# A change to a kernel

A Trainium2 kernel in raw Bass. Each change is traced through the code before it is run; then its result is given, and at the end why.

## The inputs

The reference program's inputs, by name, type and shape:

~~~text
x: float32 [4, 1024, 256]
ctx_768: float32 [4, 64, 192]
mask_BxS2_bk0: bool [4, 64]
L0_attn_W_charge: float32 [1, 256]
L0_attn_b_charge: float32 [1]
L0_attn_W_shell: float32 [64, 256]
L0_attn_b_shell: float32 [64]
L0_attn_omega: float32 [32, 64]
L0_attn_rff_bias: float32 [32]
L0_attn_W_combine: float32 [64, 320]
L0_attn_W_v: float32 [256, 256]
L0_attn_b_v: float32 [256]
L0_attn_W_out: float32 [256, 256]
L0_attn_b_out: float32 [256]
L0_attn_log_temp: float32 []
L0_xattn_W_q: float32 [256, 512]
L0_xattn_W_k: float32 [192, 512]
L0_xattn_W_v: float32 [192, 512]
L0_xattn_W_o: float32 [512, 256]
L0_xattn_b_o: float32 [256]
L0_ffn_Wr: float32 [256, 8]
L0_ffn_br: float32 [8]
L0_ffn_W1: float32 [8, 256, 1024]
L0_ffn_b1: float32 [8, 1024]
L0_ffn_W2: float32 [8, 1024, 256]
L0_ffn_b2: float32 [8, 256]
L1_attn_w_q: float32 [16, 64, 256]
L1_attn_w_k: float32 [16, 64, 256]
L1_attn_w_v: float32 [16, 64, 256]
L1_attn_w_o: float32 [256, 1024]
L1_xattn_Wq: float32 [256, 256]
L1_xattn_bq: float32 [256]
L1_xattn_Wkv: float32 [512, 192]
L1_xattn_bkv: float32 [512]
L1_xattn_Wo: float32 [256, 256]
L1_xattn_bo: float32 [256]
L1_ffn_w_gate: float32 [1024, 256]
L1_ffn_w_up: float32 [1024, 256]
L1_ffn_w_down: float32 [256, 1024]
~~~

## The kernel

This version passes the check below. Parts that the changes do not touch are left out, as marked.

~~~python
from contextlib import ExitStack
import math
import concourse.bass as bass
from concourse import mybir
P = 128
B, T, D = 4, 1024, 256
NT = T // P
DC = D // P
HALF = 512
CTX, CK = 192, 64
SHELL, RFF, ORDERS, COMB = 64, 32, 5, 64
FF = 1024
FC = FF // P
EXPERTS = 8
XH0, XD0 = 8, 64
XH1, XD1 = 16, 16
# ... lines 17 to 22 stand in the diff
TWO_PI_HI = 6.28125
TWO_PI_LO = 2.0 * math.pi - 6.28125
PI_BELOW = 3.1415925
EPS = 1e-5
F32 = mybir.dt.float32
F32R = mybir.dt.float32r
BF16 = mybir.dt.bfloat16
F16 = mybir.dt.float16
# ... lines 31 to 38 left out
def decoder_kernel(nc, a, out):
    ctx = ExitStack()
    with ctx:
        def sb(name, shape, dt=F32, stack=ctx):
            return stack.enter_context(nc.sbuf_tensor(name, shape, dt))
        def sem(name):
            return ctx.enter_context(nc.semaphore(name))
# ... lines 46 to 48 left out
        xTh = sb("xTh", [P, DC, T], F32R)
        xTl = sb("xTl", [P, DC, T], F32R)
        idf = sb("idf", [P, P])
# ... lines 52 to 88 left out
        br = sb("br", [1, EXPERTS])
# ... lines 90 to 96 left out
        nv = sb("nv", [P, NT])
        nt1 = sb("nt1", [P, NT])
        ctxT = sb("ctxT", [P, 2, CK])
        mrow4 = sb("mrow4", [1, CK // 4], I32)
        mrow = sb("mrow", [1, XH0 * CK], BF16)
        sums = sb("sums", [P, 4])
# ... lines 103 to 108 stand in the diff
                made = {n: phase.enter_context(nc.sbuf_tensor(n, s, d)) for n, s, d in names_shapes}
            return made
        S = arena([
            ("s_wsh", [P, DC, 66], F32), ("s_om", [SHELL, P], F32), ("s_wc", [SHELL, ORDERS, COMB], F32),
            ("s_wv", [P, DC, D], F32), ("s_wo", [P, DC, D], F32), ("s_bv", [P, DC], F32), ("s_bo", [P, D], F32),
            ("s_bvb", [P, DC, P], F32), ("s_lt", [P, 1], F32), ("s_t", [P, 4], F32),
            ("s_iota", [P, T], I32), ("s_dist", [P, T], F32),
            ("s_g", [P, 2048], F32), ("s_u", [P, 2048], F32), ("s_d", [P, 2048], F32),
            ("s_q", [P, 2048], F32), ("s_abs", [P, 4], F32), ("s_i8", [P, 8], F32)])
        A = arena([
            ("a_sh", [P, NT, 66], F32), ("a_sq", [P, NT, SHELL], F32), ("a_ss", [P, NT], F32),
            ("a_rn", [P, NT], F32), ("a_shn", [P, NT, P], F32),
            ("a_shTh", [SHELL, T], F32R), ("a_shTl", [SHELL, T], F32R),
            ("a_p", [SHELL, T], F32), ("a_k", [SHELL, T], F32), ("a_r", [SHELL, T], F32), ("a_phs", [SHELL, T], F32),
            ("a_phh", [SHELL, T], F32R), ("a_phl", [SHELL, T], F32R),
            ("a_y", [P, NT, ORDERS * COMB], F32), ("a_acc", [P, NT, COMB], F32), ("a_phi", [P, NT, P], F32),
            ("a_q", [P, NT], F32), ("a_v", [P, NT, D], F32),
            ("a_qs", [P, T], F32R), ("a_k1", [P, T], F32R), ("a_k2", [P, T], F32R),
            ("a_sm", [P, 2, T], F32), ("a_pe", [P, 2, T], F32), ("a_pt", [P, 2, T], F32)])
        X = arena([
            ("c_kT", [P, 4, CK], F32), ("c_vT", [P, 4, CK], F32),
            ("c_kB", [P, 4, P], F32), ("c_vB", [P, 4, P], F32), ("c_kC", [P, 2, HALF], F32), ("c_vC", [P, 2, HALF], F32),
# ... lines 131 to 136 left out
        M = arena([
# ... lines 138 to 141 left out
            ("m_h", [P, 2, HALF], F32),
            ("m_hh", [P, FC, HALF], F32R), ("m_hl", [P, FC, HALF], F32R)])
        L = arena([
            ("l_w", [P, 3, DC, P], F32), ("l_wh", [P, 3, DC, P], F32R), ("l_wl", [P, 3, DC, P], F32R),
            ("l_q0", [P, T], F32R), ("l_q1", [P, T], F32R),
# ... lines 147 to 153 stand in the diff
            ("g_t", [P, NT, D], F32), ("g_xq", [P, NT, D], BF16), ("g_xT", [P, DC, T], BF16),
            ("g_g", [P, 2, FF], F32), ("g_h", [P, 2, FF], F32), ("g_r", [P, 2, FF], F32), ("g_hq", [P, 2, FF], BF16),
            ("g_hT", [P, 2, FF], BF16), ("g_hm", [P, NT], F32), ("g_hs", [P, NT], F32), ("g_hi", [P, NT], F32)])
        s_w = sem("s_w")
        s_wq = sem("s_wq")
        s_qa = sem("s_qa")
        s_qs = sem("s_qs")
        s_gc = sem("s_gc")
        s_sa = sem("s_sa")
        s_sv = sem("s_sv")
        s_sp = sem("s_sp")
        s_xin = sem("s_xin")
        s_ctx = sem("s_ctx")
        s_xu = sem("s_xu")
        s_xb = sem("s_xb")
        s_out = sem("s_out")
        s_used = sem("s_used")
        s_xn = sem("s_xn")
        s_tr = sem("s_tr")
        s_hi = sem("s_hi")
        s_lo = sem("s_lo")
# ... lines 175 to 178 left out
        def f32(ap):
            return ap.bitcast(F32)
# ... lines 181 to 197 left out
        def ln_step(v, b, n, src, k):
# ... lines 199 to 203 left out
            else:
                v.wait_ge(s_xu, b * (NPH * NT) + (n - 1) * NT + k + 1)
# ... lines 206 to 209 left out
            lo = min(group)
# ... lines 211 to 216 left out
            for t in group:
                v.tensor_scalar(xn[:, t, :], src[:, t, :], ag[:, t, 0:1], rsd[:, t:t + 1],
                                ALU.subtract, ALU.mult).then_inc(s_xn, 1)
# ... lines 220 to 223 left out
        def ln_pe(pe, b, n, groups=range(NG)):
            for g in groups:
                pe.wait_ge(s_xn, b * (NPH * NT) + n * NT + 2 * g + 2)
# ... lines 227 to 235 left out
        def ln_group(n, g):
            bank = ps[:, 6 + g % 2, :].rearrange("p (c t) -> p c t", c=DC)
            first = min(ln_order(n)[2 * g:2 * g + 2])
# ... lines 239 to 269 left out
        def att_pe(pe, at, bl, base, q, k1, k2, val, hooks={}):
# ... lines 271 to 303 left out
            def pv(k):
# ... lines 305 to 326 left out
        def att_a(s, at, bl, base, src, hooks={}):
            n_bl = len(bl)
            def exp(k):
# ... lines 330 to 335 left out
                ins = s.activation(at.pe_[:, k % 2, 0:n], src(k)[:, 0:n], ACT.Exp, bias=nmax[:, k % 2:k % 2 + 1],
                                   accum_out=sums[:, k % 2:k % 2 + 1])
# ... lines 338 to 442 left out
                last.then_inc(a_sem["pt"], 1)
            pe.wait_ge(a_sem["qs"], b * 2 + 2)
# ... lines 445 to 449 left out
        def a_a(s, b):
# ... lines 451 to 467 left out
            for t in range(NT):
                s.wait_ge(a_sem["y"], b * NT + t + 1)
                s.copy(A["a_y"][:, t, :], ps[:, Y_BANKS[t % 4], 0:ORDERS * COMB]).then_inc(a_sem["ya"], 1)
            for g in range(2):
                cols = slice(g * HALF, (g + 1) * HALF)
                s.wait_ge(a_sem["pt"], b * 2 + g + 1)
                s.copy(A["a_k1"][:, cols], ps[:, 4 + g, :]).then_inc(a_sem["k1"], 1)
            s.wait_ge(a_sem["k1"], b * 2 + 2)
            s.copy(A["a_qs"][0:64, :], f32(A["a_k1"][0:64, :])).then_inc(a_sem["qs"], 1)
# ... lines 477 to 479 left out
        def a_v(v, b):
# ... lines 481 to 495 left out
            for g in range(2):
                cols = slice(g * HALF, (g + 1) * HALF)
                v.wait_ge(a_sem["sth"], b * 2 + g + 1)
                v.tensor_tensor(A["a_shTl"][:, cols], ps[0:SHELL, 4 + g, :], f32(A["a_shTh"][:, cols]),
                                ALU.subtract).then_inc(a_sem["stl"], 1)
# ... lines 501 to 515 left out
            for g in range(2):
                cols = slice(g * HALF, (g + 1) * HALF)
                v.wait_ge(a_sem["phh"], b * 2 + g + 1)
                v.tensor_tensor(A["a_phl"][:, cols], A["a_phs"][:, cols], f32(A["a_phh"][:, cols]), ALU.subtract).then_inc(a_sem["ph"], 1)
# ... lines 520 to 530 left out
            for g in range(2):
                cols = slice(g * HALF, (g + 1) * HALF)
                v.wait_ge(a_sem["k1"], b * 2 + g + 1)
                v.tensor_tensor(A["a_k2"][:, cols], ps[:, 4 + g, :], f32(A["a_k1"][:, cols]), ALU.subtract)
            v.drain()
            v.tensor_copy(A["a_qs"][64:128, :], f32(A["a_k2"][64:128, :])).then_inc(a_sem["qs"], 1)
# ... lines 537 to 540 left out
            def rows_scaled(k, i, n):
                v.tensor_tensor(A["a_sm"][:, k % 2, 0:n], banks_of(k)[:, 0:n], decay[:, T - n:T], ALU.mult).then_inc(AT0.s["soft"], 1)
                v.wait_ge(AT0.s["soft"], b * len(bl0) + k + 1)
                return A["a_sm"][:, k % 2, 0:n]
            def finish(k, h, i, o, r):
                v.scalar_tensor_tensor(out=x[:, i, :], in0=o, scalar=r, in1=x[:, i, :], op0=ALU.mult, op1=ALU.add).then_inc(s_xu, 1)
# ... lines 547 to 550 left out
        class Cross:
            def __init__(self, name, n, heads, hd, kv_bank, m_bank, u_bank):
                self.n, self.h, self.hd = n, heads, hd
                self.kv_bank, self.m_bank, self.u_bank = kv_bank, m_bank, u_bank
                self.hpc = P // hd
                self.nc_ = heads // self.hpc
                self.W = heads * CK
# ... lines 558 to 565 stand in the diff
            if cr is C0:
                return x0_wq, x0_wk, x0_wv, x0_wo, X["c_kB"], X["c_vB"], blk0
            return x1_wq, x1_wk, x1_wv, x1_wo, X["c_kC"], X["c_vC"], blk1
        def x_pe_kv(pe, cr, b):
            _, wk, wv, _, _, _, _ = cross_w(cr)
# ... lines 571 to 576 left out
            last.then_inc(cr.s["kv"], 1)
        def x_pe_m(pe, cr, b):
            wq, _, _, _, kB, _, _ = cross_w(cr)
            q = cr.s
            pe.wait_ge(q["bd"], b * 2 + 2)
            cw = cr.hpc * CK
            for dc in range(DC):
                for c in range(cr.nc_):
                    col = c * cw
                    o = ps[:, cr.m_bank + dc * cr.nb + col // HALF, col % HALF:col % HALF + cw]
                    last = pe.matmul(o, wq[:, c, dc * P:(dc + 1) * P], kB[:, c, 0:cw], start=True, stop=True)
            last.then_inc(q["m"], 1)
        def x_pe_bias(pe, cr, b):
            _, _, _, _, kB, _, _ = cross_w(cr)
            for c in range(2):
                last = pe.matmul(ps[:, c, :], x1_bqb[:, c, :], kB[:, c, :], start=True, stop=True)
            last.then_inc(cr.s["br"], 1)
        def x_pe_u(pe, cr, b):
            _, _, _, wo, _, vB, _ = cross_w(cr)
# ... lines 596 to 607 left out
        def x_a_m(s, cr, b):
# ... lines 609 to 611 left out
            s.activation(X["c_mh"][:, :, 0:cr.W], x_m_ps(cr), ACT.Copy, scale=sc).then_inc(q["mh"], 1)
            if cr is C1:
                s.wait_ge(q["br"], b + 1)
                s.activation(X["c_bh"][:], ps[:, 0:2, :].rearrange("p a w -> p (a w)"), ACT.Copy, scale=sc).then_inc(q["bh"], 1)
        def x_a_u(s, cr, b):
            s.wait_ge(cr.s["u"], b + 1)
            s.copy(x_u_sb(cr, "c_uh"), x_u_ps(cr)).then_inc(cr.s["uh"], 1)
        def x_kv_ps(cr, j):
            return ps[:, cr.kv_bank + j, 0:cr.nc_ * CK].rearrange("p (c k) -> p c k", k=CK)
        def x_diagonal(eng, cr, b):
            _, _, _, _, kB, vB, blk = cross_w(cr)
            for src, dst in ((X["c_kT"], kB), (X["c_vT"], vB)):
# ... lines 624 to 627 left out
                last.then_inc(cr.s["bd"], 1)
        def x_v_kv(v, cr, b):
            v.wait_ge(cr.s["kv"], b + 1)
# ... lines 631 to 635 left out
        def x_a_kv(s, cr, b):
            s.wait_ge(cr.s["kv"], b + 1)
            s.copy(X["c_kT"][:, 0:cr.nc_, :], x_kv_ps(cr, 0)).then_inc(cr.s["kvT"], 1)
            s.copy(X["c_vT"][:, 0:cr.nc_, :], x_kv_ps(cr, 1)).then_inc(cr.s["kvT"], 1)
        def x_v_m(v, cr, b):
            q = cr.s
            sc = float(cr.hd) ** -0.5
            v.wait_ge(q["mh"], b + 1)
# ... lines 644 to 646 left out
            last.then_inc(q["ml"], 1)
        def x_v_bias(v, cr, b):
            q = cr.s
            sc = float(cr.hd) ** -0.5
            if cr is C1:
                v.wait_ge(q["bh"], b + 1)
# ... lines 653 to 670 left out
        def x_pe(pe, cr, b):
# ... lines 672 to 695 left out
            def pv(t):
# ... lines 697 to 716 left out
        def x_a(s, cr, b):
            q = cr.s
            nb4 = cr.pairs // 4
            def exp(t):
# ... lines 721 to 786 left out
        m_sem = {k: sem(f"m_{k}") for k in
                 ("mean", "meanv", "sc", "idx", "w1a", "w1", "w2", "w1h", "w1l", "w2h", "w2l", "up", "h", "hh", "hl", "dn", "seen")}
        def m_pe(pe, b):
# ... lines 790 to 805 left out
            for hf in range(2):
                cols = slice(hf * HALF, (hf + 1) * HALF)
                for f in range(FC):
                    n = hf * FC + f
                    if n >= 4:
                        pe.wait_ge(m_sem["h"], b * 2 * FC + n - 3)
                    o = ps[:, n % 4, :]
                    fs = slice(f * P, (f + 1) * P)
                    if hf == 0 and f % (FC // 2) == 0:
                        pe.wait_ge(m_sem["w1l"], b * 2 + 2 * f // FC + 1)
                    for c in range(DC):
                        last = mm3(pe, o, M["m_w1h"][:, c, fs], M["m_w1l"][:, c, fs], xTh[:, c, cols], xTl[:, c, cols], c == 0, c == DC - 1)
                    last.then_inc(m_sem["up"], 1)
                if hf == 0:
                    pe.wait_ge(m_sem["w2l"], b + 1)
                pe.wait_ge(m_sem["hl"], b * 2 * FC + (hf + 1) * FC)
                for t in range(4):
                    n = hf * 4 + t
                    if n >= 2:
                        pe.wait_ge(s_xu, b * (NPH * NT) + 2 * NT + n - 1)
# ... lines 826 to 830 left out
                    last.then_inc(m_sem["dn"], 1)
        def m_a(s, b):
            ln_a(s, b, 2)
            for f in range(2):
                if f == 0:
                    s.wait_ge(m_sem["w1a"], b * 16 + 16)
                else:
                    s.wait_ge(m_sem["w1"], b * 48 + 48)
                s.copy(M["m_w1h"][:, :, f * HALF:(f + 1) * HALF], M["m_w1"][:, :, f * HALF:(f + 1) * HALF]).then_inc(m_sem["w1h"], 1)
            s.wait_ge(m_sem["w2"], b * 16 + 16)
            s.copy(M["m_w2h"][:], M["m_w2"][:]).then_inc(m_sem["w2h"], 1)
            for n in range(2 * FC):
                s.wait_ge(m_sem["up"], b * 2 * FC + n + 1)
                if n >= 2:
                    s.wait_ge(m_sem["hl"], b * 2 * FC + n - 1)
                s.activation(M["m_h"][:, n % 2, :], ps[:, n % 4, :], ACT.Relu, bias=M["m_b1"][:, n % FC:n % FC + 1]).then_inc(m_sem["h"], 1)
        def m_v(v, b):
            v.wait_ge(m_sem["mean"], b + 1)
            v.tensor_scalar(M["m_mean"][:], ps[:, 0:2, 0], 1.0 / T, None, ALU.mult).then_inc(m_sem["meanv"], 1)
            v.wait_ge(m_sem["sc"], b + 1)
# ... lines 851 to 854 left out
            v.max_index(M["m_idx"][:], M["m_top"][:], M["m_sc"][:]).then_inc(m_sem["idx"], 1)
            ln_lo(v, b, 2)
            for f in range(2):
                cols = slice(f * HALF, (f + 1) * HALF)
                v.wait_ge(m_sem["w1h"], b * 2 + f + 1)
                v.tensor_tensor(M["m_w1l"][:, :, cols], M["m_w1"][:, :, cols], f32(M["m_w1h"][:, :, cols]), ALU.subtract).then_inc(m_sem["w1l"], 1)
            v.wait_ge(m_sem["w2h"], b + 1)
            v.tensor_tensor(M["m_w2l"][:], M["m_w2"][:], f32(M["m_w2h"][:]), ALU.subtract).then_inc(m_sem["w2l"], 1)
            v.wait_ge(s_xb, b * 4 + 3)
            for n in range(2 * FC):
                v.wait_ge(m_sem["h"], b * 2 * FC + n + 1)
                if n == FC:
                    v.wait_ge(m_sem["dn"], b * NT + 4)
                v.tensor_copy(M["m_hh"][:, n % FC, :], M["m_h"][:, n % 2, :]).then_inc(m_sem["hh"], 1)
                v.wait_ge(m_sem["hh"], b * 2 * FC + n + 1)
                v.tensor_tensor(M["m_hl"][:, n % FC, :], M["m_h"][:, n % 2, :], f32(M["m_hh"][:, n % FC, :]), ALU.subtract).then_inc(m_sem["hl"], 1)
                if n % FC == FC - 1:
                    for t in range(4):
                        k = n // FC * 4 + t
                        v.wait_ge(m_sem["dn"], b * NT + k + 1)
                        v.tensor_tensor(x[:, k, :], x[:, k, :], ps[:, 4 + k % 2, 0:D], ALU.add).then_inc(s_xu, 1)
                        ln_step(v, b, 3, x, k)
        def m_g(g, b):
            g.wait_ge(s_xn, b * (NPH * NT) + 3 * NT)
            g.wait_ge(m_sem["w1"], b * 48 + 48)
            g.tensor_tensor(x[:], x[:], M["m_b2"][:].unsqueeze(1).to_broadcast([P, NT, D]), ALU.add).then_inc(s_xb, 1)
        def m_sp(sp, b):
            sp.wait_ge(m_sem["idx"], b + 1)
            sp.sem_inc(m_sem["seen"], 1)
            e = sp.value_load(M["m_idx"][0:1, 0:1], min_val=0, max_val=EXPERTS - 1)
            sp.dma_start(M["m_w1"][:, :, 0:HALF], a["m_w1"][bass.ds(e, 1), :, 0:HALF].rearrange("o (c p) f -> p (o c) f", p=P)).then_inc(m_sem["w1a"], 16)
            sp.dma_start(M["m_w1"][:, :, HALF:FF], a["m_w1"][bass.ds(e, 1), :, HALF:FF].rearrange("o (c p) f -> p (o c) f", p=P)).then_inc(m_sem["w1"], 16)
            sp.dma_start(M["m_b1"][:], a["m_b1"][bass.ds(e, 1)].rearrange("o p f -> p (o f)")).then_inc(m_sem["w1"], 16)
            sp.dma_start(M["m_b2"][:], a["m_b2"][bass.ds(e, 1)].to_broadcast([P, D])).then_inc(m_sem["w1"], 16)
            sp.dma_start(M["m_w2"][:], a["m_w2"][bass.ds(e, 1)].rearrange("o (c p) f -> p (o c) f", p=P)).then_inc(m_sem["w2"], 16)
        bl1 = [(h, i) for h in range(2) for i in range(NT - 1, -1, -1)]
        NB1 = len(bl1)
        l_sem = {k: sem(f"l_{k}") for k in (
            "w", "wh", "wl",
            "k", "ks", "kh", "kl", "dup0", "dup1",
# ... lines 895 to 918 stand in the diff
                           c == 0, c == DC - 1)
            last.then_inc(done, 1)
        def l_values(pe, g, bank):
            for t in range(4):
                tok = slice((4 * g + t) * P, (4 * g + t + 1) * P)
                for c in range(DC):
                    last = mm3(pe, ps[:, bank, t * P:(t + 1) * P], xTh[:, c, tok], xTl[:, c, tok], L["l_wh"][:, 2, c, :],
                               L["l_wl"][:, 2, c, :], c == 0, c == DC - 1)
            last.then_inc(q_["v"], 1)
        def l_turn_o(pe, g, bank):
            for t in range(4):
                last = pe.transpose(ps[:, bank, t * P:(t + 1) * P], L["l_o"][:, 4 * g + t, :], idf[:])
            last.then_inc(q_["ot"], 1)
        def l_out(pe, g, bank):
            for t in range(2):
                tok = slice((2 * g + t) * P, (2 * g + t + 1) * P)
                last = pe.matmul(ps[:, bank, t * D:(t + 1) * D], L["l_oT"][:, tok], L["l_wo"][:], start=True, stop=True)
            last.then_inc(q_["wo"], 1)
        def l_score(pe, it, k, first=False):
            h, i = bl1[k % NB1]
            n = (i + 1) * P
            pair = it + k // NB1
            if k % NB1 == 0 or k % NB1 == NT:
                pe.wait_ge(q_["ql"], pair * 2 + h + 1)
                pe.wait_ge(q_[f"dup{h}"], pair * 32 + 32)
            if not (first and k < 2):
                pe.wait_ge(q_["exp"], it * NB1 + k - 1)
            s = banks_of(k)
            for c0 in range(0, n, HALF):
                c1 = min(n, c0 + HALF)
                lhs = LQ[h][:, i * P:(i + 1) * P]
# ... lines 950 to 965 stand in the diff
                pe.wait_ge(q_["v3"], it * 2 + 1)
# ... lines 967 to 982 stand in the diff
            n = b * HP
            pe.wait_ge(s_lo, ln_done(b, 3))
            pe.wait_ge(q_["wl"], n + 2)
            for hf in range(2):
                l_proj(pe, 1, hf, 2 + hf, q_["k"])
            for hf in range(2):
# ... lines 989 to 1037 stand in the diff
                    if k > 11:
                        pe.wait_ge(q_["xo"], it * 4 - 3 + k - 11)
                    l_out(pe, k - 11, 6)
        def l_pe_end(pe, b):
            last_pair = b * HP + HP - 1
            pe.wait_ge(q_["o"], last_pair * 2 + 2)
# ... lines 1044 to 1047 left out
            pe.wait_ge(q_["oh"], last_pair * 2 + 2)
            for g in range(4):
                if g == 2:
                    x_pe_m(pe, C1, b)
                if g >= 2:
                    pe.wait_ge(s_xu, b * (NPH * NT) + 3 * NT + 2 * g - 2)
                l_out(pe, g, 7 - g % 2)
            x_pe_bias(pe, C1, b)
# ... lines 1056 to 1077 stand in the diff
        def l_key_upper(s, n, h):
            mine, _ = own(h)
            s.wait_ge(q_["ks"], n * 2 + 2)
            s.copy(LK1[h][mine, :], L["l_ks"][mine, :]).then_inc(q_["kh"], 1)
        def l_query_upper(s, n, h):
            mine, _ = own(h)
            s.wait_ge(q_["qs"], n * 2 + 2)
            s.copy(LQ[h][mine, :], L["l_qs"][mine, :]).then_inc(q_["qh"], 1)
        def l_value_upper(s, n, h):
            s.wait_ge(q_["vs"], n * 2 + 2)
            s.copy(L["l_v"][:, 0, :, h * SD:(h + 1) * SD], L["l_vs"][:, :, h * SD:(h + 1) * SD]).then_inc(q_["v1"], 1)
        def l_stage(s, n, m, hf, bank):
            made, staged = (("k", "ks"), ("q", "qs"), ("v", "vs"))[m]
            s.wait_ge(q_[made], n * 2 + hf + 1)
            if m == 0:
                s.copy(L["l_ks"][:, halves(hf)], ps[:, bank, :]).then_inc(q_[staged], 1)
            elif m == 1:
                s.activation(L["l_qs"][:, halves(hf)], ps[:, bank, :], ACT.Copy, scale=0.125).then_inc(q_[staged], 1)
            else:
                s.copy(L["l_vs"][:, 4 * hf:4 * hf + 4, :].rearrange("p t d -> p (t d)"), ps[:, bank, :]).then_inc(q_[staged], 1)
        def l_a_first(s, b):
            n = b * HP
            l_w_a(s, n)
            for m in range(2):
                for hf in range(2):
                    l_stage(s, n, m, hf, 2 + 2 * m + hf)
                if m == 0:
                    l_key_upper(s, n, 0)
                else:
                    l_query_upper(s, n, 0)
# ... lines 1108 to 1163 stand in the diff
                    s.dma_start(L["l_wo"][:], a["l_wo"][bass.ds(hp, 1)].rearrange("o p d -> p (o d)")).then_inc(q_["wod"], 16)
        def l_a_end(s, b):
            last_pair = b * HP + HP - 1
            for g in range(2):
                l_copy_o(s, last_pair, g, 7 - g)
        def l_max(v, it, k, first=False):
            _, i = bl1[k % NB1]
            v.wait_ge(q_["score"], it * NB1 + k + 1)
            if not (first and k < 2):
# ... lines 1173 to 1192 stand in the diff
        def l_w_v(v, n):
            v.wait_ge(q_["wh"], n + 1)
            v.tensor_tensor(L["l_wl"][:], L["l_w"][:], f32(L["l_wh"][:]), ALU.subtract).then_inc(q_["wl"], 1)
        def l_query_lower(v, n, h):
            mine, other = own(h)
            v.wait_ge(q_["qh"], n * 2 + h + 1)
            v.tensor_tensor(LQ[h][other, :], L["l_qs"][mine, :], f32(LQ[h][mine, :]), ALU.subtract).then_inc(q_["ql"], 1)
# ... lines 1200 to 1229 stand in the diff
            x_v_kv(v, C1, b)
            for t in range(NT):
                if t == NT // 2:
                    x_v_m(v, C1, b)
                v.wait_ge(q_["wo"], last_pair * 4 + t // 2 + 1)
                v.tensor_tensor(x[:, t, :], x[:, t, :], ps[:, 7 - (t // 2) % 2, (t % 2) * D:(t % 2 + 1) * D], ALU.add).then_inc(s_xu, 1)
                ln_step(v, b, 4, x, t)
            v.sem_inc(q_["xo"], 4)
        def l_key_lower(g, n, h):
            mine, _ = own(h)
            g.wait_ge(q_["kh"], n * 2 + h + 1)
            if h == 1:
                g.wait_ge(q_["v3"], n * 2 + 1)
            g.tensor_tensor(LK2[h][mine, :], L["l_ks"][mine, :], f32(LK1[h][mine, :]), ALU.subtract).then_inc(q_["kl"], 1)
        def l_value_lower(g, n, h):
            cols = slice(h * SD, (h + 1) * SD)
            g.wait_ge(q_["v1"], n * 2 + h + 1)
            if h == 1:
                g.wait_ge(q_["kl"], n * 2 + 2)
            g.tensor_tensor(L["l_vr"][:], L["l_vs"][:, :, cols], L["l_v"][:, 0, :, cols], ALU.subtract).then_inc(q_["vr"], 1)
            g.tensor_tensor(L["l_v"][:, 1, :, cols], L["l_vs"][:, :, cols], L["l_v"][:, 0, :, cols], ALU.subtract).then_inc(q_["v2"], 1)
            g.wait_ge(q_["vr"], n * 2 + h + 1)
            g.wait_ge(q_["v2"], n * 2 + h + 1)
            g.tensor_tensor(L["l_v"][:, 2, :, cols], L["l_vr"][:], L["l_v"][:, 1, :, cols], ALU.subtract).then_inc(q_["v3"], 1)
        def l_g_first(g, b):
            l_key_lower(g, b * HP, 0)
            l_value_lower(g, b * HP, 0)
            l_key_lower(g, b * HP, 1)
        def l_g_body(g, it, more):
            l_value_lower(g, it, 1)
            if more:
# ... lines 1261 to 1276 stand in the diff
        def g_pe(pe, b):
            def turn_x(g):
                pe.wait_ge(g_sem["xq"], b * 2 + g + 1)
                o = psb(6 + g)
                for c in range(DC):
                    for t in range(4):
                        last = pe.transpose(o[:, c * HALF + t * P:c * HALF + (t + 1) * P], G["g_xq"][:, 4 * g + t, c * P:(c + 1) * P], idb[:])
                last.then_inc(g_sem["tp"], 1)
            def updown(t):
                tok = slice(t * P, (t + 1) * P)
                for m, w in ((0, wg_q), (1, wu_q)):
                    if t >= 1:
                        pe.wait_ge(g_sem["si" if m == 0 else "gh"], b * NT + t)
                    for n in range(2):
                        for c in range(DC):
                            last = pe.matmul(ps[:, 2 * m + n, :], G["g_xT"][:, c, tok], w[:, c, n * HALF:(n + 1) * HALF],
# ... lines 1293 to 1301 left out
            def down(t):
                pe.wait_ge(g_sem["hT"], b * NT + t + 1)
                if t >= 2:
                    pe.wait_ge(s_xu, b * (NPH * NT) + 5 * NT + t - 1)
# ... lines 1306 to 1319 left out
        def g_v(v, b):
            for g in range(2):
# ... lines 1322 to 1334 left out
                v.tensor_scalar(G["g_xq"][:, four, :], G["g_t"][:, four, :], MAGIC, 127.0, ALU.subtract, ALU.min).then_inc(g_sem["xq"], 1)
            def hidden(t):
# ... lines 1337 to 1342 left out
                hm, hs, hi = G["g_hm"][:, t:t + 1], G["g_hs"][:, t:t + 1], G["g_hi"][:, t:t + 1]
# ... lines 1344 to 1348 left out
                v.reciprocal(hs, hm).then_inc(g_sem["hs"], 1)
                v.tensor_scalar(hi, hm, wsc[:, 2:3], None, ALU.mult)
            def add(t):
                v.wait_ge(g_sem["dn"], b * NT + t + 1)
                v.scalar_tensor_tensor(out=x[:, t, :], in0=ps[:, 6 + t % 2, 0:D], scalar=G["g_hi"][:, t:t + 1],
                                       in1=x[:, t, :], op0=ALU.mult, op1=ALU.add).then_inc(s_xu, 1)
            hidden(0)
            for t in range(NT):
# ... lines 1357 to 1361 left out
                v.tensor_scalar(G["g_hq"][:, t % 2, :], G["g_r"][:, t % 2, :], MAGIC, 127.0, ALU.subtract, ALU.min).then_inc(g_sem["hq"], 1)
# ... lines 1363 to 1367 left out
                s.wait_ge(g_sem["tp"], b * 2 + g + 1)
# ... lines 1369 to 1434 left out
        def setup_a(s):
# ... lines 1436 to 1446 left out
            s.copy(wsh_h[:], S["s_wsh"][:]).then_inc(s_sa, 1)
            s.copy(om_h[:], S["s_om"][:]).then_inc(s_sa, 1)
            s.wait_ge(s_sv, 2)
            s.copy(wc_h[:], S["s_wc"][:].rearrange("p m o -> p (m o)")).then_inc(s_sa, 1)
            s.copy(ones_r[:], ones_f[0:2, :]).then_inc(s_sa, 1)
            s.wait_ge(s_sp, 1)
            s.copy(wvo_h[:], ps[:, 0, :].rearrange("p (c d) -> p c d", c=DC)).then_inc(s_sa, 1)
# ... lines 1454 to 1512 left out
        def _(sp):
            for dst, src in quant_loads:
                sp.dma_start(dst, src).then_inc(s_wq, 16)
            for dst, src in loads:
                sp.dma_start(dst, src).then_inc(s_w, 16)
            sp.sem_inc(s_used, 1)
            sp.sem_inc(l_sem["wl"], 1)
            sp.sem_inc(l_sem["xo"], 1)
            with sp.Fori(0, B) as b:
                sp.wait_ge(s_used, b + 1)
                sp.dma_start(xin[:], a["x"][bass.ds(b, 1)].rearrange("o (t p) d -> p (o t) d", p=P)).then_inc(s_xin, 16)
                sp.dma_start(ctxT[:, 0, :], a["ctxT"][bass.ds(b, 1), 0:P].rearrange("o c k -> (o c) k")).then_inc(s_ctx, 16)
# ... lines 1525 to 1532 stand in the diff
            setup_g(g)
            g.wait_ge(s_sv, SV)
            g.sem_inc(s_out, 16)
            with g.Fori(0, B) as b:
                g.wait_ge(s_out, b * 16 + 16)
                g.wait_ge(s_xn, b * (NPH * NT) + NT)
                g.tensor_tensor(x[:], xin[:], bvo[:].unsqueeze(1).to_broadcast([P, NT, D]), ALU.add).then_inc(s_xb, 1)
                g.wait_ge(C0.s["kvT"], b * 2 + 2)
# ... lines 1541 to 1544 left out
                with g.Fori(0, HP - 1) as hp:
                    l_g_body(g, b * HP + hp, True)
                l_g_body(g, b * HP + HP - 1, False)
                x_g(g, C1, b, x1_bo)
        @block.scalar
        def _(s):
            setup_a(s)
            s.wait_ge(s_sv, SV)
            with s.Fori(0, B) as b:
# ... lines 1554 to 1570 left out
                s.wait_ge(s_xu, b * (NPH * NT) + NPH * NT)
                s.dma_start(out[bass.ds(b, 1)].rearrange("o (t p) d -> p (o t) d", p=P), x[:]).then_inc(s_out, 16)
        @block.vector
        def _(v):
# ... lines 1575 to 1595 left out
        def _(pe):
            setup_pe(pe)
            pe.wait_ge(s_sv, SV)
            with pe.Fori(0, B) as b:
                ln_pe(pe, b, 0)
                a_pe(pe, b)
                pe.wait_ge(s_xu, b * (NPH * NT) + 1 * NT)
# ... lines 1603 to 1612 left out
                pe.wait_ge(s_xu, b * (NPH * NT) + 4 * NT)
# ... lines 1614 to 1673 left out
~~~

## The check

Each version is built for the chip and then run in the instruction-level simulator with its race detector on. The run must end, and the outputs must be finite and agree with the reference within bounds. A version can fail by a data race, a semaphore race, a deadlock, NaN or inf, wrong values, a read of memory that it has not written, or a refusal by the build. The simulator fills memory that was never written with NaN and refuses most reads of bytes that still belong to an earlier tile.

## Change 1, to the kernel above

~~~diff
--- before.py
+++ after.py
@@ -17,6 +17,8 @@
 SD = 64
 HP = 8
 NPH = 6
+NS = 4
+AHEAD = 5
 NEG = -1.0e30
 MASKED = -float(2.0 ** 127)
 MAGIC = 12582912.0
@@ -103,6 +105,7 @@
         nmax = sb("nmax", [P, 4])
         rec = sb("rec", [P, 4])
         recs = sb("recs", [P, 2, NT])
+        lsum = sb("lsum", [P, 2, NT])
         ps = ctx.enter_context(nc.psum_tensor("ps", [P, 8, HALF], F32))
         def arena(names_shapes):
             with ExitStack() as phase:
@@ -147,7 +150,7 @@
             ("l_k10", [P, T], F32R), ("l_k11", [P, T], F32R), ("l_k20", [P, T], F32R), ("l_k21", [P, T], F32R),
             ("l_ks", [P, T], F32), ("l_qs", [P, T], F32), ("l_vs", [P, NT, P], F32),
             ("l_v", [P, 3, NT, P], BF16), ("l_vr", [P, NT, SD], F32),
-            ("l_pe", [P, 2, T], F32), ("l_pt", [P, 2, 2, T], F16), ("l_o", [P, NT, P], F32),
+            ("l_pe", [P, 2, T], F32), ("l_ph", [P, NS, 2 * T], F16), ("l_pt", [P, NS, 2 * NT, P], F16), ("l_o", [P, NT, P], F32),
             ("l_oT", [P, T], F32), ("l_wo", [P, D], F32)])
         G = arena([
             ("g_amx", [P, NT], F32), ("g_s", [P, NT], F32), ("g_inv", [P, NT], F32), ("g_ig", [P, NT], F32), ("g_iu", [P, NT], F32),
@@ -558,8 +561,10 @@
                 self.nb = self.W // HALF
                 self.pairs = heads // 2
                 self.s = {k: sem(f"{name}_{k}") for k in
-                          ("kv", "kvT", "bd", "m", "mh", "ml", "u", "uh", "ul", "br", "bh", "b2",
+                          ("kv", "kvT" if n == 1 else "br", "bd", "m", "mh", "ml", "u", "uh", "ul", "b2",
                            "sc", "mx", "sm", "ex", "su", "pn", "tp", "th", "tl", "pv")}
+                if n == 4:
+                    self.s["bh"] = sem(f"{name}_bh")
         C0 = Cross("x0", 1, XH0, XD0, 4, 6, 4)
         C1 = Cross("x1", 4, XH1, XD1, 0, 2, 2)
         def cross_w(cr):
@@ -895,24 +900,19 @@
             "q", "qs", "qh", "ql",
             "v", "vs", "v1", "vr", "v2", "v3",
             "score", "max", "exp", "rc",
-            "tp", "p1", "p2", "pv",
+            "hi", "lo", "pt0", "pt1", "pt2", "pt3", "pv",
             "o", "ot", "oh",
             "wod", "wo", "xo")}
         q_ = l_sem
         LQ = [L["l_q0"], L["l_q1"]]
         LK1 = [L["l_k10"], L["l_k11"]]
         LK2 = [L["l_k20"], L["l_k21"]]
-        def banks_in(i):
-            return i // 4 + 1
-        def parts(k):
-            return sum(banks_in(bl1[j % NB1][1]) for j in range(k))
-        NP1 = parts(NB1)
         def own(h):
             return (slice(0, 64), slice(64, 128)) if h == 0 else (slice(64, 128), slice(0, 64))
         def halves(hf):
             return slice(hf * HALF, (hf + 1) * HALF)
-        def part_cols(i, j):
-            return slice(j * HALF, min((j + 1) * HALF, (i + 1) * P))
+        def turned(it, k):
+            return q_[f"pt{k % NS}"], (it * (NB1 // NS) + k // NS + 1) * 16
         def l_proj(pe, m, hf, bank, done):
             for c in range(DC):
                 last = mm3(pe, ps[:, bank, :], L["l_wh"][:, m, c, :], L["l_wl"][:, m, c, :], xTh[:, c, halves(hf)], xTl[:, c, halves(hf)],
@@ -950,16 +950,6 @@
                 pe.matmul(s[:, c0:c1], lhs, LK1[h][:, c0:c1], start=True, stop=False)
                 pe.matmul(s[:, c0:c1], lhs, LK2[h][:, c0:c1], start=False, stop=c1 < n)
             pe.matmul(s[:, n - P:n], idb[:], causal[:], start=False, stop=True).then_inc(q_["score"], 1)
-        def l_turn(pe, it, k, first=False):
-            _, i = bl1[k % NB1]
-            pe.wait_ge(q_["exp"], it * NB1 + k + 1)
-            for j in range(i + 1):
-                if j % 4 == 0 and not (first and k == 0) and j // 4 < banks_in(bl1[(k - 1) % NB1][1]):
-                    pe.wait_ge(q_["p2"], it * NP1 + parts(k - 1) + j // 4 + 1)
-                o = ps[:, 4 + j // 4, (j % 4) * P:(j % 4 + 1) * P]
-                last = pe.transpose(o, L["l_pe"][:, k % 2, j * P:(j + 1) * P], idf[:])
-                if j == i or j % 4 == 3:
-                    last.then_inc(q_["tp"], 1)
         def l_pv(pe, it, k, first, more):
             h, i = bl1[k]
             if k == 0:
@@ -967,16 +957,14 @@
                 pe.wait_ge(q_["xo"], it * 4 - 3 if not first else it * 4 + 1)
             if k == NT:
                 pe.wait_ge(q_["v3"], it * 2 + 2)
-                if more:
-                    pe.wait_ge(q_["qs"], it * 2 + 4)
-                else:
+                if not first:
                     pe.wait_ge(q_["oh"], it * 2)
-            pe.wait_ge(q_["p2"], it * NP1 + parts(k + 1))
+            pe.wait_ge(*turned(it, k))
             o = ps[:, 6 + h, i * SD:(i + 1) * SD]
             products = [(0, 0), (0, 1), (0, 2), (1, 0), (1, 1)]
             for j in range(i + 1):
                 for n, (pp, vv) in enumerate(products):
-                    last = pe.matmul(o, L["l_pt"][:, k % 2, pp, j * P:(j + 1) * P], L["l_v"][:, vv, j, h * SD:(h + 1) * SD],
+                    last = pe.matmul(o, L["l_pt"][:, k % NS, pp * (i + 1) + j, :], L["l_v"][:, vv, j, h * SD:(h + 1) * SD],
                                      start=j == 0 and n == 0, stop=j == i and n == len(products) - 1)
             last.then_inc(q_["pv"], 1)
         def l_pe_first(pe, b):
@@ -989,49 +977,32 @@
                 l_proj(pe, 0, hf, 4 + hf, q_["q"])
             for g in range(2):
                 l_values(pe, g, 6 + g)
-            l_score(pe, n, 0, True)
-            l_score(pe, n, 1, True)
-            l_turn(pe, n, 0, True)
-            l_score(pe, n, 2, True)
+            for k in range(AHEAD):
+                l_score(pe, n, k, True)
         def l_pe_body(pe, it, first, more):
             for k in range(NB1):
-                if k + 1 < NB1 or more:
-                    l_turn(pe, it, k + 1)
+                if k + AHEAD < NB1 or more:
+                    l_score(pe, it, k + AHEAD)
                 l_pv(pe, it, k, first, more)
-                if k + 3 < NB1 or more:
-                    l_score(pe, it, k + 3)
+                if more and k in (0, 1):
+                    if k == 0:
+                        pe.wait_ge(q_["wl"], it + 3)
+                    l_proj(pe, 1, k, 4 + k, q_["k"])
                 if not first and k == 1:
                     pe.wait_ge(q_["o"], it * 2)
                     l_turn_o(pe, 0, 7)
                 if not first and k == 2:
                     pe.wait_ge(q_["oh"], it * 2 - 1)
                     l_turn_o(pe, 1, 7)
-                if more and k == 3:
-                    pe.wait_ge(q_["wl"], it + 3)
-                    if first:
-                        pe.wait_ge(q_["vs"], it * 2 + 2)
-                    else:
-                        pe.wait_ge(q_["oh"], it * 2)
-                    l_proj(pe, 1, 0, 7, q_["k"])
-                if more and k == 4:
-                    pe.wait_ge(q_["ks"], it * 2 + 3)
-                    l_proj(pe, 1, 1, 7, q_["k"])
-                if more and k == 5:
-                    pe.wait_ge(q_["ks"], it * 2 + 4)
-                    l_proj(pe, 0, 0, 7, q_["q"])
-                if more and k == 6:
-                    pe.wait_ge(q_["qs"], it * 2 + 3)
-                    l_proj(pe, 0, 1, 7, q_["q"])
+                if more and k in (3, 4):
+                    pe.wait_ge(q_["ks"], it * 2 + k)
+                    l_proj(pe, 0, k - 3, k + 1, q_["q"])
+                if more and k in (6, 7):
+                    pe.wait_ge(q_["qs"], it * 2 + k - 3)
+                    l_values(pe, k - 6, k - 2)
                 if k == 9:
                     pe.wait_ge(q_["o"], it * 2 + 1)
-                if more and k == 9:
-                    l_values(pe, 0, 6)
-                if more and k == 10:
-                    pe.wait_ge(q_["vs"], it * 2 + 3)
-                    l_values(pe, 1, 6)
                 if not first and k == 11:
-                    if more:
-                        pe.wait_ge(q_["vs"], it * 2 + 4)
                     pe.wait_ge(q_["oh"], it * 2)
                     pe.wait_ge(q_["wod"], it * 16)
                 if not first and 11 <= k < 15:
@@ -1056,22 +1027,22 @@
             pe.wait_ge(C1.s["ml"], b + 1)
             x_pe_u(pe, C1, b)
         def l_exp(s, it, k, first=False):
-            _, i = bl1[k % NB1]
+            h, i = bl1[k % NB1]
             n = (i + 1) * P
             s.wait_ge(q_["max"], it * NB1 + k + 1)
             if not (first and k < 2):
-                s.wait_ge(q_["tp"], it * NP1 + parts(k - 1))
-                s.wait_ge(q_["rc"], it * NB1 + k - 1)
+                s.wait_ge(q_["lo"], it * NB1 + k - 1)
+            if not (first and k < NB1) and i == NT - 1:
+                s.wait_ge(q_["rc"], (it + k // NB1) * 2 + h - 1)
             s.activation(L["l_pe"][:, k % 2, 0:n], banks_of(k)[:, 0:n], ACT.Exp, bias=nmax[:, k % 2:k % 2 + 1],
-                         accum_out=sums[:, k % 2:k % 2 + 1]).then_inc(q_["exp"], 1)
-        def l_upper(s, it, k, first):
-            _, i = bl1[k]
-            if not (first and k < 2):
-                s.wait_ge(q_["pv"], it * NB1 + k - 1)
-            for j in range(banks_in(i)):
-                here = part_cols(i, j)
-                s.wait_ge(q_["tp"], it * NP1 + parts(k) + j + 1)
-                s.copy(L["l_pt"][:, k % 2, 0, here], ps[:, 4 + j, 0:here.stop - here.start]).then_inc(q_["p1"], 1)
+                         accum_out=lsum[:, h, i:i + 1]).then_inc(q_["exp"], 1)
+        def l_upper(s, it, k, first=False):
+            _, i = bl1[k % NB1]
+            n = (i + 1) * P
+            s.wait_ge(q_["exp"], it * NB1 + k + 1)
+            if not (first and k < NS):
+                s.wait_ge(*turned(it, k - NS))
+            s.copy(L["l_ph"][:, k % NS, 0:n], L["l_pe"][:, k % 2, 0:n]).then_inc(q_["hi"], 1)
         def l_w_a(s, n):
             s.wait_ge(q_["w"], n * 16 + 16)
             s.copy(L["l_wh"][:], L["l_w"][:]).then_inc(q_["wh"], 1)
@@ -1108,56 +1079,62 @@
             for hf in range(2):
                 l_stage(s, n, 2, hf, 6 + hf)
             l_value_upper(s, n, 0)
-            l_exp(s, n, 0, True)
             l_key_upper(s, n, 1)
             l_query_upper(s, n, 1)
+            l_exp(s, n, 0, True)
+            l_exp(s, n, 1, True)
+            l_upper(s, n, 0, True)
+            l_exp(s, n, 2, True)
+            l_upper(s, n, 1, True)
+            l_exp(s, n, 3, True)
+            l_upper(s, n, 2, True)
         def l_copy_o(s, pair, g, bank):
             s.wait_ge(q_["ot"], pair * 2 + g + 1)
             s.copy(L["l_oT"][:, halves(g)], ps[:, bank, :]).then_inc(q_["oh"], 1)
         def l_a_body(s, it, hp, first, more):
             for k in range(NB1):
-                l_upper(s, it, k, first)
-                if k + 1 < NB1 or more:
-                    l_exp(s, it, k + 1, first)
+                if k + 4 < NB1 or more:
+                    l_exp(s, it, k + 4, first)
+                if k + 3 < NB1 or more:
+                    l_upper(s, it, k + 3, first)
                 if k == 0:
                     if not first:
                         s.wait_ge(q_["pv"], it * NB1)
                     l_value_upper(s, it, 1)
-                if not first and k == 2:
-                    s.wait_ge(q_["ot"], it * 2 - 1)
-                    s.wait_ge(q_["xo"], it * 4 - 3)
-                    s.copy(L["l_oT"][:, halves(0)], ps[:, 7, :]).then_inc(q_["oh"], 1)
-                if not first and k == 3:
-                    s.wait_ge(q_["ot"], it * 2)
-                    s.copy(L["l_oT"][:, halves(1)], ps[:, 7, :]).then_inc(q_["oh"], 1)
-                if more and k == 1:
+                if more and k == 0:
                     s.wait_ge(q_["v"], it * 2 + 2)
                     l_w_a(s, it + 1)
+                if not first and k == 2:
+                    s.wait_ge(q_["xo"], it * 4 - 3)
+                    l_copy_o(s, it - 1, 0, 7)
+                if not first and k == 3:
+                    l_copy_o(s, it - 1, 1, 7)
+                if more and k == 2:
+                    s.wait_ge(q_["kl"], it * 2 + 2)
+                    l_stage(s, it + 1, 0, 0, 4)
+                if more and k == 3:
+                    l_stage(s, it + 1, 0, 1, 5)
                 if more and k == 4:
-                    s.wait_ge(q_["kl"], it * 2 + 2)
-                    l_stage(s, it + 1, 0, 0, 7)
-                if more and k == 5:
-                    l_stage(s, it + 1, 0, 1, 7)
-                if more and k == 6:
                     s.wait_ge(q_["score"], it * NB1 + NT)
                     l_key_upper(s, it + 1, 0)
                     s.wait_ge(q_["ql"], it * 2 + 2)
-                    l_stage(s, it + 1, 1, 0, 7)
+                    l_stage(s, it + 1, 1, 0, 4)
+                if more and k == 5:
+                    l_stage(s, it + 1, 1, 1, 5)
+                if more and k == 6:
+                    l_query_upper(s, it + 1, 0)
                 if more and k == 7:
-                    l_stage(s, it + 1, 1, 1, 7)
+                    s.wait_ge(q_["v3"], it * 2 + 2)
+                    l_stage(s, it + 1, 2, 0, 4)
                 if more and k == 8:
-                    l_query_upper(s, it + 1, 0)
-                if more and k == 10:
-                    s.wait_ge(q_["v3"], it * 2 + 2)
-                    l_stage(s, it + 1, 2, 0, 6)
-                if more and k == 11:
-                    l_stage(s, it + 1, 2, 1, 6)
+                    l_stage(s, it + 1, 2, 1, 5)
+                if more and k == 9:
                     s.wait_ge(q_["pv"], it * NB1 + NT)
                     l_value_upper(s, it + 1, 0)
-                if more and k == 13:
+                if more and k == 12:
                     s.wait_ge(q_["score"], it * NB1 + NB1)
                     l_key_upper(s, it + 1, 1)
-                if more and k == 14:
+                if more and k == 13:
                     l_query_upper(s, it + 1, 1)
                 if k == 15:
                     s.wait_ge(q_["xo"], it * 4 + 1)
@@ -1173,20 +1150,15 @@
                 v.wait_ge(q_["exp"], it * NB1 + k - 1)
             v.tensor_reduce(nmax[:, k % 2:k % 2 + 1], banks_of(k)[:, 0:(i + 1) * P], AX.X, ALU.max, negate=True).then_inc(q_["max"], 1)
         def l_lower(v, it, k):
-            _, i = bl1[k]
-            for j in range(banks_in(i)):
-                here = part_cols(i, j)
-                v.wait_ge(q_["p1"], it * NP1 + parts(k) + j + 1)
-                v.tensor_tensor(L["l_pt"][:, k % 2, 1, here], ps[:, 4 + j, 0:here.stop - here.start],
-                                L["l_pt"][:, k % 2, 0, here], ALU.subtract).then_inc(q_["p2"], 1)
-        def l_inverse(v, it, k, first):
-            h, i = bl1[k]
-            v.wait_ge(q_["exp"], it * NB1 + k + 1)
-            if k % NT == 0 and not first:
-                v.wait_ge(q_["o"], it * 2 - 1 + h)
-            v.reciprocal(recs[:, h, i:i + 1], sums[:, k % 2:k % 2 + 1]).then_inc(q_["rc"], 1)
+            _, i = bl1[k % NB1]
+            n = (i + 1) * P
+            v.wait_ge(q_["hi"], it * NB1 + k + 1)
+            v.tensor_tensor(L["l_ph"][:, k % NS, n:2 * n], L["l_pe"][:, k % 2, 0:n], L["l_ph"][:, k % NS, 0:n],
+                            ALU.subtract).then_inc(q_["lo"], 1)
         def l_finish(v, pair, h):
-            v.wait_ge(q_["rc"], pair * NB1 + (h + 1) * NT)
+            v.wait_ge(q_["exp"], pair * NB1 + (h + 1) * NT)
+            v.reciprocal(recs[:, h, :], lsum[:, h, :]).then_inc(q_["rc"], 1)
+            v.wait_ge(q_["rc"], pair * 2 + h + 1)
             v.wait_ge(q_["pv"], pair * NB1 + (h + 1) * NT)
             v.tensor_tensor(L["l_o"][:, :, h * SD:(h + 1) * SD], ps[:, 6 + h, :].rearrange("p (i d) -> p i d", d=SD),
                             recs[:, h, :].unsqueeze(2).to_broadcast([P, NT, SD]), ALU.mult).then_inc(q_["o"], 1)
@@ -1200,30 +1172,33 @@
         def l_v_first(v, b):
             n = b * HP
             l_w_v(v, n)
-            l_query_lower(v, n, 0)
-            l_max(v, n, 0, True)
-            l_max(v, n, 1, True)
+            for h in range(2):
+                l_query_lower(v, n, h)
+            for k in range(AHEAD):
+                l_max(v, n, k, True)
+                if k >= 2:
+                    l_lower(v, n, k - 2)
         def l_v_body(v, it, first, more):
             for k in range(NB1):
-                l_lower(v, it, k)
-                l_inverse(v, it, k, first)
-                if k + 2 < NB1 or more:
-                    l_max(v, it, k + 2)
+                if k + AHEAD < NB1 or more:
+                    l_max(v, it, k + AHEAD)
+                if k + 3 < NB1 or more:
+                    l_lower(v, it, k + 3)
                 if not first and k == 0:
                     l_finish(v, it - 1, 1)
                 if more and k == 1:
                     l_w_v(v, it + 1)
+                if more and k == 7:
+                    l_query_lower(v, it + 1, 0)
                 if k == 8:
                     l_finish(v, it, 0)
-                if more and k == 9:
-                    l_query_lower(v, it + 1, 0)
+                if more and k == 14:
+                    l_query_lower(v, it + 1, 1)
                 if not first and k >= 12:
                     g = k - 12
                     v.wait_ge(q_["wo"], it * 4 - 3 + g)
                     v.tensor_tensor(x[:, 2 * g:2 * g + 2, :].rearrange("p t d -> p (t d)"), x[:, 2 * g:2 * g + 2, :].rearrange("p t d -> p (t d)"),
                                     ps[:, 6, :], ALU.add).then_inc(q_["xo"], 1)
-                if k == 2:
-                    l_query_lower(v, it, 1)
         def l_v_end(v, b):
             last_pair = b * HP + HP - 1
             l_finish(v, last_pair, 1)
@@ -1261,16 +1236,41 @@
                 l_key_lower(g, it + 1, 0)
                 l_value_lower(g, it + 1, 0)
                 l_key_lower(g, it + 1, 1)
-        def l_sp_body(sp, b, hp):
-            it = b * HP + hp
-            sp.wait_ge(s_xu, b * (NPH * NT) + 3 * NT)
+        def l_load_w(sp, it, hp):
             sp.wait_ge(q_["wl"], it + 1)
             sp.dma_start(L["l_w"][:], a["l_w"][bass.ds(hp, 1)].rearrange("o p m c e -> p (o m) c e")).then_inc(q_["w"], 16)
+        def l_dup(sp, it, h):
+            mine, other = own(h)
+            sp.wait_ge(q_["kl"], it * 2 + h + 1)
+            sp.dma_start(f32(LK1[h][other, :]), f32(LK1[h][mine, :])).then_inc(q_[f"dup{h}"], 16)
+            sp.dma_start(f32(LK2[h][other, :]), f32(LK2[h][mine, :])).then_inc(q_[f"dup{h}"], 16)
+        def l_flip(sp, it, k, first=False):
+            _, i = bl1[k % NB1]
+            n = (i + 1) * P
+            sp.wait_ge(q_["lo"], it * NB1 + k + 1)
+            sp.sem_inc(m_sem["seen"], 1)
+            if not (first and k < NS):
+                sp.wait_ge(q_["pv"], it * NB1 + k - NS + 1)
+                sp.sem_inc(m_sem["seen"], 1)
+            sp.dma_start_transpose(L["l_pt"][:, k % NS, 0:2 * (i + 1), :], L["l_ph"][:, k % NS, 0:2 * n]).then_inc(q_[f"pt{k % NS}"], 16)
+        def l_sp_first(sp, b):
+            n = b * HP
+            sp.wait_ge(s_xu, b * (NPH * NT) + 3 * NT)
+            l_load_w(sp, n, 0)
             for h in range(2):
-                mine, other = own(h)
-                sp.wait_ge(q_["kl"], it * 2 + h + 1)
-                sp.dma_start(f32(LK1[h][other, :]), f32(LK1[h][mine, :])).then_inc(q_[f"dup{h}"], 16)
-                sp.dma_start(f32(LK2[h][other, :]), f32(LK2[h][mine, :])).then_inc(q_[f"dup{h}"], 16)
+                l_dup(sp, n, h)
+            for k in range(3):
+                l_flip(sp, n, k, True)
+        def l_sp_body(sp, it, hp, first, more):
+            for k in range(NB1):
+                if more and k == 0:
+                    l_load_w(sp, it + 1, hp + 1)
+                if k + 3 < NB1 or more:
+                    l_flip(sp, it, k + 3, first)
+                if more and k == 7:
+                    l_dup(sp, it + 1, 0)
+                if more and k == 14:
+                    l_dup(sp, it + 1, 1)
         g_sem = {k: sem(f"g_{k}") for k in ("xq", "tp", "xT", "gt", "up", "si", "gh", "hq", "ht", "hT", "dn", "hs", "gr")}
         def psb(bank):
             return ps[:, bank, :].bitcast(BF16)
@@ -1525,8 +1525,11 @@
                 sp.dma_start(ctxT[0:64, 1, :], a["ctxT"][bass.ds(b, 1), P:CTX].rearrange("o c k -> (o c) k")).then_inc(s_ctx, 16)
                 sp.dma_start(mrow4[:], a["mask"][bass.ds(b, 1)]).then_inc(s_ctx, 16)
                 m_sp(sp, b)
-                with sp.Fori(0, HP) as hp:
-                    l_sp_body(sp, b, hp)
+                l_sp_first(sp, b)
+                l_sp_body(sp, b * HP, 0, True, True)
+                with sp.Fori(1, HP - 1) as hp:
+                    l_sp_body(sp, b * HP + hp, hp, False, True)
+                l_sp_body(sp, b * HP + HP - 1, HP - 1, False, False)
             sp.wait_ge(s_out, 16 * B + 16)
         @block.gpsimd
         def _(g):
~~~

### Trace

1. The hunks, in order.
- Constants NS=4 and AHEAD=5.
- `lsum` [P,2,NT], 64 bytes.
- Arena L: `l_ph` is new, and `l_pt` becomes [P,4,16,128] F16.
- Cross: semaphores `kvT`, `br`, `bh` are made per instance.
- `l_sem`: `tp,p1,p2` give way to `hi,lo,pt0..pt3`; `turned` is added.
- PE: `l_turn` is gone; `l_pv`, `l_pe_first` and `l_pe_body` are reordered, with projections on banks 4 and 5.
- ScalarE: `l_exp`, `l_upper`, `l_a_first`, `l_a_body`.
- VectorE: `l_lower`, `l_finish`, `l_v_first`, `l_v_body`.
- SP: `l_load_w`, `l_dup`, `l_flip`, `l_sp_first`, `l_sp_body`, and the outer loop that calls them.

2. Space. Arena L in bytes: w tiles 9216, q 8192, k 16384, ks/qs/vs 12288, v 6144, vr 2048, pe 8192, ph 16384, pt 16384, o 4096, oT 4096, wo 1024, which gives 104448. Arena A: 2112+2048+64+4096+8192+16384+8192+10240+2048+4096+32+8192+12288+24576 = 102560. Each arena leaves its `ExitStack` before the next is made, so they overlay. The growth over A is under 2 KiB, and no refusal follows from it.

3. Semaphore count. `l_sem` loses 3 names and gains 6. C0 loses `br` and `bh`; C1 loses `kvT`. The net is zero. `x_pe_bias` uses `br` and is called for C1 only, and `x_a_m` touches `br` and `bh` under `if cr is C1`. Whether `x_v_kv` names `kvT` for C1 lies in lines left out, so nothing rests on it.

4. Transpose operands. `l_flip` sends F16 `l_ph[:, slot, 0:2n]` to `l_pt[:, slot, 0:2(i+1), :]`, for instance [128,2048] to [128,16,128]. SP issues it, the dtype is 2 bytes and the destination is SBUF. The Trainium skill (DMA: Bandwidth & Descriptors) asks for exactly HWDGE, 2-byte, SBUF destination and no two transposing streams at once; only SP transposes in the printed lines. `l_pv` reads block `pp*(i+1)+j`, the upper half for pp=0 and the lower half for pp=1. The layout agrees.

5. Ring counts. `turned(it,k)` waits on `pt{k%4}` for (it*4+k//4+1)*16. At it=0, k=0 that is 16; at k=15 it is `pt3` at 64, the fourth flip of slot 3. `l_upper` at k=3 of a later pair asks `turned(it,-1)`: `pt3` at it*64, the previous pair's total. `l_flip` k waits `pv` at it*16+k-3, so slot reuse follows the read of block k-4. Closed.

6. `l_pe` and `lsum`. `l_exp` k waits `lo` at it*16+k-1, so `l_lower` k-2 has finished, and with it `hi` k-2. For `lsum`, the exp with i=7 of pair p waits `rc` at 2p+h-1, which is `l_finish(p-1,h)`. `l_finish` waits `exp` through its head before `reciprocal`, then `rc` before using `recs`. Closed.

7. Prologue. PE issues scores 0..4; score k waits `exp` at k-1, so score 4 needs exp 2. ScalarE runs exp 0, exp 1, upper 0, exp 2, upper 1, exp 3, upper 2. VectorE runs max 0, 1, 2, lower 0, max 3, lower 1, max 4, lower 2. Exp 2 needs max 2 and lower 0; lower 0 needs upper 0, which precedes exp 2. Score 3 needs exp 1 only. The prologue drains, and SP's flips 0..2 follow `lo`.

8. Body, it=0, first pair, more=True. PE trip 0: `l_score(pe, it, 5)` waits `exp` at 4 (exp 3, in the prologue) and raises `score` to 6. `l_pv` 0 waits `v3` at 1, `xo` and `pt0` at 16, all reachable. Then `if more and k in (0, 1)` with k=0 runs `pe.wait_ge(q_["wl"], it + 3)`, that is `wl` >= 3.

9. Question: who raises `wl` to 3? SP's `sp.sem_inc(l_sem["wl"], 1)` gives 1. `l_v_first` calls `l_w_v(v, 0)`, giving 2, which matches PE's `q_["wl"], n + 2` in `l_pe_first`. The third increment is `l_w_v(v, 1)`, placed in `l_v_body` under `if more and k == 1`.

10. VectorE up to that line. Trip 0: `l_max(v, it, 5)` waits `score` at 6, met by score 5; `l_lower` 3 waits `hi` at 4, met by ScalarE trip 0 (exp 4, upper 3). Trip 1 begins with `l_max(v, it, 6)`, whose `v.wait_ge(q_["score"], it * NB1 + k + 1)` asks `score` >= 7. Only afterwards come `l_lower` 4 and then `l_w_v`.

11. Question: can score 6 be issued earlier? Scores 0..4 come from `l_pe_first`, score 5 from trip 0, and score 6 from trip 1's `l_score(pe, it, k + AHEAD)`. Trip 1 stands after the `wl` wait in PE's stream, and that wait stops the stream. `score` therefore stays at 6, VectorE stays in `l_max` 6, and `wl` stays at 2. PE waits for VectorE and VectorE for PE.

12. Could the other legs break the cycle? ScalarE's `l_w_a(s, 1)` in trip 0 raises `wh` to 2 once `v` is 2 and the weight load lands; SP's `l_load_w` waits `wl` at 2, which is met. They supply the input of `l_w_v` but cannot move VectorE past `l_max` 6. The old code placed the same PE wait at k=3, by which point scores through 5 had been issued and VectorE's trip 1 needed only max 3. The increased lead and the earlier wait together close the ring.

13. Remaining places. Banks 4 and 5 pass from k to q to v projections through waits on `ks` (it*2+3, +4) and `qs` (it*2+3, +4). `l_qs` overwrites wait `ql`, `l_ks` overwrites wait `kl`, and `l_vs` overwrites wait `v3`. No race shows in these lines.

14. Weighing. The steps before the stall show no conflicting access and no unwritten read. The ring of steps 8 to 11 depends on fixed stream positions and counts, so it is met on every schedule in the first pair of the first batch. The forecast is a hang: PE at `wl` >= 3, VectorE at `score` >= 7.

Verdict before the run: it deadlocks (chance of passing: 3 in 100).

### Result

The version deadlocked.

~~~text
DeadlockException: Deadlock detected!
simulate(): machine quiescent with 20 timeline(s) still parked — deadlock:
  Core 0: DVE waits for PE, PE waits for DVE.
  The program has branches, so an instruction said to be still to come may never run.
  Core 0: DVE is stuck at I-2981 (EventSemaphore, just before kernel.py:1151): l_score (Sem226) is 6 and must be >= 7. PE I-5196 (Matmult,
~~~

## Trying a fix

Step 11 found it: DVE stands in `l_max` 6 with `l_score` at 6, needing 7, while PE waits for `wl` at 3. `l_w_v(v, it + 1)` must precede that `l_max`; moving it to trip 0 keeps `AHEAD` and the early projection.

~~~diff
--- before.py
+++ after.py
@@ -1187,5 +1187,5 @@
                 if not first and k == 0:
                     l_finish(v, it - 1, 1)
-                if more and k == 1:
+                if more and k == 0:
                     l_w_v(v, it + 1)
                 if more and k == 7:
~~~

In trip 0 VectorE needs score 5, which PE issues before its `wl` wait, and `wh`, which ScalarE raises after exp 4 and the load SP starts in its trip 0. None of these needs score 6. The `v` wait before `l_w_a` still protects `l_wl`. Tracing the later bank, copy and duplicate waits finds no second ring. The remaining risk is a race or a layout fault in the transposes, or a fault in left-out lines, hidden until now. Chance of passing: 82 in 100.

The patched version passed the check.

The run confirms that the ring is gone and that the check finds nothing behind it; the patched version was not run on a chip. The patch cures the fault and keeps every part of the change. It gives up some freedom: `l_max` 6 and `l_lower` 4 now stand behind the wait for `wh`. "must precede that `l_max`" is too strong: by the counts, the `wl` wait after PE's trip 1 score would also do (not run).

## Why change 1 failed

The rule comes from the code: an engine's stream stops at a wait until its semaphore rises, so the awaited increment must not need anything that stands behind that wait. A chip would hang too; the Trainium skill's hang page lists unsatisfiable semaphore waits as a cause. In the old kernel the wait came at k=3, after score 6, and VectorE's trip 1 needed only `l_max` 3.

The trace in hindsight. Steps 8 to 11 decided it. The message shows VectorE with `l_score` at 6 needing 7, and PE and VectorE waiting for each other; PE's own wait lies in the part that is cut off, and the passing run, which differs only in the trip of `l_w_v`, bears out that it was the wait for `wl`. Step 12 undercounts where it says "scores through 5 had been issued": in the old body trip 3 issued `l_score(pe, it, k + 3)`, score 6, before its `wl` wait. Step 4 is false in "exactly HWDGE, 2-byte, SBUF destination and no two transposing streams at once": the DMA page also lists a partition multiple of 16, 32-byte alignment and no accumulate; 128 partitions meet the first, and slots of 4096 bytes keep the second if the tiles themselves start on 32 bytes, which the printed lines do not show. Step 3 left `x_v_kv` open on left-out lines; since the patched version changes only the trip of `l_w_v` and passes, this did not stop it.

To carry over. When a software pipeline's lead is lengthened, a wait is moved to an earlier trip or an increment to a later one, count for every trip that has the wait, the first included, which increments the waiting engine must itself have issued before the other engine can reach the increment it waits for.
